# A change to a kernel

A Trainium2 kernel in raw Bass. Each change is traced through the code before it is run; then its result is given, and at the end why.

## The inputs

From the reference program:

~~~python
kernel_name = 'mk_adaln_attn_ffn_d1_seqx_r4_553b1d'
~~~

The reference program's inputs, by name, type and shape:

~~~text
x: float32 [8, 512, 256]
cond_1024: float32 [8, 256]
L0_cond_Wx: float32 [256, 256]
L0_cond_Wh: float32 [256, 256]
L0_cond_b: float32 [256]
L0_attn_A_log: float32 [64]
L0_attn_D: float32 [256]
L0_attn_C_re: float32 [256, 64]
L0_attn_C_im: float32 [256, 64]
L0_attn_log_dt: float32 [256]
L0_cond2_W_f: float32 [256, 256]
L0_cond2_b_f: float32 [256]
L0_cond2_W_i: float32 [256, 256]
L0_cond2_b_i: float32 [256]
L0_cond2_W_h: float32 [256, 256]
L0_cond2_b_h: float32 [256]
L0_ffn_router_w: float32 [256, 16]
L0_ffn_router_b: float32 [16]
L0_ffn_w_gate: float32 [16, 256, 352]
L0_ffn_w_up: float32 [16, 256, 352]
L0_ffn_w_down: float32 [16, 352, 256]
L0_ffn_sw_gate: float32 [256, 352]
L0_ffn_sw_up: float32 [256, 352]
L0_ffn_sw_down: float32 [352, 256]
~~~

## The kernel

This version passes the check below. Parts that the changes do not touch are left out, as marked.

~~~python
from contextlib import ExitStack
import concourse.bass as bass
from concourse import mybir
F32 = mybir.dt.float32
I32 = mybir.dt.int32
BF16 = mybir.dt.bfloat16
ACT = mybir.ActivationFunctionType
ALU = mybir.AluOpType
AX = mybir.AxisListType
P = 128
B, S, D = 8, 512, 256
C = D // P
TB = S // P
R = B * TB
Q = 32
J = P // Q
W = D // J
FILL = 256
G = 8
NST = 64
NH = NST // Q
NG = D // J
CG = 4
NCH = NG // CG
F = 352
FT = [(0, 128), (128, 128), (256, 96)]
NE, K = 16, 2
CAP = int(-(-1.25 * B * S * K // NE))
CT = CAP // P
HALF = CAP // 2
N = B * S
EPS = 1e-8
EARLY = 2
def build(nc, x_tok, x_steps, h0_rec, h0_gate, wx_d, wh_d, b_rec_d, a_bc_d, a_q_d, dt_bc_d, dt_q_d, c_q_d, d_k_d,
          gate_w, gate_b, router_w, router_b, sh_gate, sh_up, sh_down, ex_gate, ex_up, ex_down,
          ident_d, consts_d, iota_t_d, tri_d, resets_d, iota_e_d, out, stage):
    k_pad = nc.dram_tensor("k_pad", [D, 2 * P], F32).ap()
    slots_in = nc.dram_tensor("slots_in", [NE * CAP, D], F32).ap()
    slots_out = nc.dram_tensor("slots_out", [NE * CAP, D], F32).ap()
    with ExitStack() as ctx:
        def sb(name, shape, dt=F32):
            return ctx.enter_context(nc.sbuf_tensor(name, shape, dt))
        def sem(name):
            return ctx.enter_context(nc.semaphore(name))
        xtok = sb("xtok", [P, R, D])
        big = sb("big", [P, R * D])
        uT = big[:, :].rearrange("p (k t b) -> p k t b", k=C, b=B)
        hidT = big[:, :].rearrange("p (c r t) -> p c r t", c=C, t=P)
        tok = sb("tok", [P, R * D])
        u_tok = tok[:, :].rearrange("p (g j r) -> p g j r", j=J, r=R)
        hid_tok = tok[:, :].rearrange("p (r d) -> p r d", d=D)
        mid = sb("mid", [P, R * D])
        x1T = mid[:, :].rearrange("p (c r t) -> p c r t", c=C, t=P)
        arena = sb("arena", [P, 11776])
        wx = sb("wx", [P, C, D])
        wh = sb("wh", [P, C, D])
        brow = sb("brow", [1, D])
        h0r = sb("h0r", [P, C, B])
        h0g = sb("h0g", [P, C, B])
        a_bc = sb("a_bc", [P, NST])
        a_q = sb("a_q", [P, NH])
        dt_bc = sb("dt_bc", [P, NG, J])
        dt_q = sb("dt_q", [P, NG])
        c_q = sb("c_q", [P, NG, NH])
        d_k = sb("d_k", [P, NCH])
        dta_q = sb("dta_q", [P, NG, NH])
# ... lines 67 to 70 left out
        rb = sb("rb", [P, NE])
        ident = sb("ident", [P, P])
        consts = sb("consts", [P, 8])
        iota_t = sb("iota_t", [P, P])
# ... lines 75 to 80 left out
        hring = sb("hring", [P, 2 * G, C, B])
        def part(at, shape):
            n = 1
            for s in shape:
                n *= s
            v = arena[:, at:at + n]
            if len(shape) == 2:
                return v.rearrange("p (a b) -> p a b", a=shape[0])
            if len(shape) == 3:
                return v.rearrange("p (a b c) -> p a b c", a=shape[0], b=shape[1])
            if len(shape) == 4:
                return v.rearrange("p (a b c d) -> p a b c d", a=shape[0], b=shape[1], c=shape[2])
            return v
# ... lines 94 to 113 left out
        ssil = part(8000, [2, 512])
        xg = mid[:, 0:2560].rearrange("p (z t d) -> p z t d", z=2, t=CT)
        xgT = mid[:, 2560:3840].rearrange("p (c t) -> p c t", c=C)
        eact = mid[:, 3840:5760].rearrange("p (f t) -> p f t", f=3)
        esil = mid[:, 5760:6400].rearrange("p (z t) -> p z t", z=2)
# ... lines 119 to 122 left out
        NGB = 8
        gath = mid[:, 0:NGB * D].rearrange("p (z d) -> p z d", z=NGB)
        ps = ctx.enter_context(nc.psum_tensor("ps", [P, 8, 512], F32))
        names = """s_const s_x s_ps0 s_zero s_dtm s_dta s_lam s_kq s_kqe s_kc s_kmm s_kev s_sum s_zt s_h s_xdone s_hist
            s_utr s_uev s_ust s_pa s_pe s_qa s_qe s_tmm s_st s_xc s_qmm s_y s_ytr s_x1 s_c s_out
            s_x1tr s_x1ev s_gmm s_fic s_r s_ap s_ip s_new s_q s_w s_cs s_hid s_htr s_hev s_hadd s_lg s_lge s_ltr s_z s_e s_cnt s_rank s_idx
            s_sw s_smm s_ssil s_sact s_sdn s_sacc s_sc s_zf
            s_xtr s_xev s_emm s_esil s_eact s_edn s_eev s_comb""".split()
        sems = {n: sem(n) for n in names}
        (s_const, s_x, s_ps0, s_zero, s_dtm, s_dta, s_lam, s_kq, s_kqe, s_kc, s_kmm, s_kev, s_sum, s_zt, s_h, s_xdone, s_hist,
         s_utr, s_uev, s_ust, s_pa, s_pe, s_qa, s_qe, s_tmm, s_st, s_xc, s_qmm, s_y, s_ytr, s_x1, s_c, s_out,
         s_x1tr, s_x1ev, s_gmm, s_fic, s_r, s_ap, s_ip, s_new, s_q, s_w, s_cs, s_hid, s_htr, s_hev, s_hadd, s_lg, s_lge, s_ltr, s_z, s_e, s_cnt, s_rank, s_idx,
         s_sw, s_smm, s_ssil, s_sact, s_sdn, s_sacc, s_sc, s_zf,
         s_xtr, s_xev, s_emm, s_esil, s_eact, s_edn, s_eev, s_comb) = [sems[n] for n in names]
        s_xs = [sem("s_xs0"), sem("s_xs1")]
        s_kst = sem("s_kst")
        s_late = sem("s_late")
        s_t0 = [sem("s_t00"), sem("s_t01")]
        s_yst = [sem("s_yst0"), sem("s_yst1")]
        s_ew = [sem("s_ew0"), sem("s_ew1")]
        s_xg = [sem("s_xg0"), sem("s_xg1")]
        s_g = [sem(f"s_g{i}") for i in range(NGB)]
        block = ctx.enter_context(nc.Block())
        loads = ((wx, wx_d), (brow, b_rec_d), (tri, tri_d), (wh, wh_d), (h0r, h0_rec), (a_q, a_q_d), (dt_q, dt_q_d), (a_bc, a_bc_d),
                 (dt_bc, dt_bc_d), (c_q, c_q_d), (d_k, d_k_d), (consts, consts_d), (iota_t, iota_t_d))
        late = ((ident, ident_d), (h0g, h0_gate), (gw, gate_w), (gb, gate_b), (rw, router_w), (rb, router_b),
                (resets, resets_d), (iota_e, iota_e_d))
        LOADED, LATE = 16 * len(loads), 16 * len(late)
        @block.sync
        def _(sp):
            for z in range(2):
                sp.dma_start(xst[:, z], x_steps[z]).then_inc(s_xs[z], 16)
            for dst, src in loads:
                sp.dma_start(dst[:], src).then_inc(s_const, 16)
            sp.wait_ge(s_zero, 1)
            sp.dma_start(k_pad[:, 0:P].rearrange("(c p) t -> p c t", p=P), zero[:, 0:C * P].rearrange("p (c t) -> p c t", c=C)).then_inc(s_kst, 16)
            for dst, src in late:
                sp.dma_start(dst[:], src).then_inc(s_late, 16)
            sp.dma_start(xtok[:], x_tok).then_inc(s_x, 16)
            sp.wait_ge(s_kst, 16)
            kv = k_pad[:, P:2 * P].rearrange("(c q j) t -> j c q t", c=J, j=CG)
            def ahead(i, z):
                sp.wait_ge(s_xdone, 2 * i + z + 1)
                sp.dma_start(xst[:, z], x_steps[bass.ds(2 * i + 2 + z, 1)].rearrange("o p k t b -> (o p) k t b")).then_inc(s_xs[z], 16)
            with sp.Fori(0, NCH) as i:
                for z in range(2):
                    ahead(i, z)
                sp.wait_ge(s_kev, i + 1)
                for j in range(CG):
                    sp.dma_start(kv[j, :, bass.ds(i, 1)].rearrange("c q t -> (c q) t"), ksb[Q * j:Q * j + J]).then_inc(s_kst, 16)
            with sp.Fori(NCH, S // G // 2 - 1) as i:
                for z in range(2):
                    ahead(i, z)
            for e in range(NE):
                sp.dma_start(slots_in[e * CAP:(e + 1) * CAP].rearrange("(p t) d -> p (t d)", p=P), zero[:]).then_inc(s_zf, 16)
            sp.wait_ge(s_kst, 16 + 16 * CG * NCH)
            kt = bass.AP(k_pad.tensor, 1, [[1, P], [2 * P * NG, J], [2 * P, NG], [1, P]])
            def toeplitz(z, chunk):
                for g in range(CG):
                    sp.dma_start(tp[:, z, g, :, 0:P], kt[:, :, bass.ds(chunk * CG + g, 1), :].rearrange("p j o t -> p j (o t)")).then_inc(s_t0[z], 16)
            for z in range(2):
                toeplitz(z, z)
            with sp.Fori(1, NCH // 2) as i:
                for z in range(2):
                    sp.wait_ge(s_tmm, 2 * i + z - 1)
                    toeplitz(z, 2 * i + z)
            if stage == 1:
                sp.wait_ge(s_x1, NCH)
                sp.dma_start(out, xtok[:]).then_inc(s_out, 16)
                sp.wait_ge(s_out, 16)
                return
            if stage == 2:
                sp.wait_ge(s_hid, 2 * B)
                sp.dma_start(out.rearrange("p r d -> p (r d)"), big[:]).then_inc(s_out, 16)
                sp.wait_ge(s_out, 16)
                return
            sp.wait_ge(s_x1, NCH)
            sp.dma_start(swg, sh_gate).then_inc(s_sw, 16)
            sp.dma_start(swu, sh_up).then_inc(s_sw, 16)
            sp.dma_start(swd, sh_down).then_inc(s_sw, 16)
            def weights(z, e):
                sp.dma_start(ewg[:, z], ex_gate[bass.ds(e, 1)].rearrange("o p c f -> (o p) c f")).then_inc(s_ew[z], 16)
                sp.dma_start(ewu[:, z], ex_up[bass.ds(e, 1)].rearrange("o p c f -> (o p) c f")).then_inc(s_ew[z], 16)
                sp.dma_start(ewd[:, z], ex_down[bass.ds(e, 1)].rearrange("o p c f -> (o p) c f")).then_inc(s_ew[z], 16)
            def inputs(z, e):
                sp.dma_start(xg[:, z], slots_in[bass.ds(e * CAP, CAP)].rearrange("(t p) d -> p t d", p=P)).then_inc(s_xg[z], 16)
            sp.wait_ge(s_idx, 1)
            for z in range(2):
# ... lines 211 to 214 left out
            def results(z, e):
                sp.dma_start(slots_out[bass.ds(e * CAP, CAP)].rearrange("(t p) d -> p t d", p=P), yo[:, z]).then_inc(s_yst[z], 16)
            with sp.Fori(0, NE // 2 - 1) as i:
                for z in range(2):
                    sp.wait_ge(s_xtr, 6 * i + 3 * z + 3)
# ... lines 220 to 227 left out
            for r in range(R):
                sp.wait_ge(s_comb, 2 * r + 2)
                sp.dma_start(out[:, r], xtok[:, r]).then_inc(s_out, 16)
            sp.wait_ge(s_out, 16 * R)
        @block.gpsimd
        def _(pool):
            pool.memset(zero[:], 0.0).then_inc(s_zero, 1)
            def decay_args(z, chunk, done):
                d = dta_q[:, bass.ds(CG * chunk, CG), :].rearrange("p g h -> p (g h)")
                pool.tensor_tensor(qx[:, z], d.unsqueeze(2).to_broadcast([P, CG * NH, P]), iota_t[:].unsqueeze(1).to_broadcast([P, CG * NH, P]), ALU.mult).then_inc(done, 1)
            def power_args(z, chunk):
                pool.tensor_tensor(tp[:, z, :, :, P:P + NST].rearrange("p g j n -> p (g j) n"), dt_bc[:, bass.ds(CG * chunk, CG), :].rearrange("p g j -> p (g j)").unsqueeze(2).to_broadcast([P, CG * J, NST]),
                                   a_bc[:].unsqueeze(1).to_broadcast([P, CG * J, NST]), ALU.mult).then_inc(s_pa, 1)
            pool.wait_ge(s_const, LOADED)
            pool.wait_ge(s_dta, 1)
            decay_args(0, 0, s_kq)
            with pool.Fori(1, NCH) as i:
                pool.wait_ge(s_zero, 1)
                pool.wait_ge(s_kmm, i)
# ... lines 247 to 253 left out
            def conv_args(s, z):
                pool.wait_ge(s_zero, 1)
                pool.wait_ge(s_tmm, s + 1)
                power_args(z, s + 2)
                pool.wait_ge(s_zero, 1)
                pool.wait_ge(s_qmm, 2 * s + 2)
                decay_args(z, s + 2, s_qa)
            with pool.Fori(0, NCH // 2 - 1) as i:
                for z in range(2):
                    conv_args(2 * i + z, z)
            if stage == 1:
                return
            def gate_products(n, b, z, first):
                v = lambda m: gbuf[:, z, m]
                pool.wait_ge(s_zero, 1)
                pool.wait_ge(s_r, n + 1)
                pool.tensor_tensor(v(4), v(0), v(2), ALU.mult).then_inc(s_ap, 1)
                pool.tensor_tensor(v(5), v(1), v(2), ALU.mult).then_inc(s_ip, 1)
                if not first:
                    hidden_sum(n - 1, b - (1 - z), 1 - z)
                pool.wait_ge(s_zero, 1)
# ... lines 275 to 281 left out
            def hidden_sum(n, b, z):
                pool.wait_ge(s_zero, 1)
                pool.wait_ge(s_cs, n + 1)
                pool.tensor_tensor(hidT[:, z, bass.ds(TB * b, TB), :].rearrange("p r t -> p (r t)"), gbuf[:, z, 7], gbuf[:, z, 6], ALU.add).then_inc(s_hid, 1)
            for z in range(2):
                gate_products(z, 0, z, z == 0)
            with pool.Fori(1, B) as b:
                for z in range(2):
                    gate_products(2 * b + z, b, z, False)
            hidden_sum(2 * B - 1, B - 1, 1)
            if stage == 2:
                return
            for n in range(2 * B):
                b, c = n // 2, n % 2
                pool.wait_ge(s_hev, n + 1)
                pool.tensor_tensor(xtok[:, 4 * b:4 * b + 4, c * P:(c + 1) * P], xtok[:, 4 * b:4 * b + 4, c * P:(c + 1) * P],
                                   hid_tok[:, 4 * b:4 * b + 4, c * P:(c + 1) * P], ALU.add).then_inc(s_hadd, 1)
            for b in range(EARLY):
                for f, (f0, fw) in enumerate(FT):
                    nf = 3 * b + f
                    pool.wait_ge(s_ssil, nf + 1)
# ... lines 303 to 307 left out
            for r in range(R):
                for k in range(K):
                    pool.indirect_dma_start(out=slots_in[:, :], out_offset=bass.IndirectOffsetOnAxis(ap=idx[:, k, r:r + 1], axis=0),
                                            in_=hid_tok[:, r, :], in_offset=None, bounds_check=NE * CAP - 1, oob_is_err=False).then_inc(s_sc, 16)
            for z in range(2):
                pool.wait_ge(s_yst[z], 8 * NE)
# ... lines 314 to 320 left out
        def _(pe):
# ... lines 322 to 325 left out
            def keep_up(columns):
                nc.tensor.matmul(ps[:, 6, 0:columns], zero16[:, 0:P], zero16[:, 0:columns], start=True, stop=True)
            def kernel_sums():
                for h in range(NH):
                    for j in range(CG):
                        last = nc.tensor.matmul(ps[Q * j:Q * j + J, 2, 0:P], cblk[:, j, h], qx[:, 0, NH * j + h], start=h == 0, stop=h == NH - 1, tile_position=(0, Q * j))
                last.then_inc(s_kmm, 1)
            def xpart(bank, t):
                for k in range(C):
                    for j in range(J):
                        nc.tensor.matmul(ps[Q * j:Q * j + B, bank, t * W:(t + 1) * W], xst[:, bank, k, t], wx[:, k, j * W:(j + 1) * W],
                                         start=t == 0 and k == 0, stop=False, skip_group_check=True, tile_position=(0, Q * j))
                for j in range(J):
                    last = nc.tensor.matmul(ps[Q * j:Q * j + B, bank, t * W:(t + 1) * W], tri[0:1, 1, 0:B], brow[:, j * W:(j + 1) * W],
                                            start=False, stop=False, skip_group_check=True, tile_position=(0, Q * j))
                return last
# ... lines 342 to 344 left out
            last.then_inc(s_xdone, 1)
            def steps(i, bank, more, kernel):
                for t in range(G):
                    n = bank * G + t
# ... lines 349 to 354 left out
                    if more:
                        if t == 0:
                            pe.wait_ge(s_xs[1 - bank], 16 * i + 16 + 16 * bank)
                        last = xpart(1 - bank, t)
                        if t == G - 1:
# ... lines 360 to 366 left out
            IT = S // G // 2
# ... lines 368 to 375 left out
            pe.wait_ge(s_hist, 2 * IT)
            pe.wait_ge(s_late, LATE)
            n = 0
            for tb in range(TB):
                for k in range(C):
                    for bq in range(2):
                        if n >= 4:
                            pe.wait_ge(s_uev, n - 3)
                        for b in range(4):
                            last = nc.tensor.transpose(ps[:, 2 + n % 4, b * P:(b + 1) * P], uT[:, k, S - (tb + 1) * P:S - tb * P, 4 * bq + b], ident[:])
                        last.then_inc(s_utr, 1)
                        n += 1
            def own_block(s, z, wait):
# ... lines 389 to 391 left out
                for g in range(CG):
                    if wait and g % 2 == 0:
                        pe.wait_ge(s_y, 2 * s - 3 + g // 2)
                    o = (g % 2) * (P + NST)
                    for j in range(J):
                        last = nc.tensor.matmul(ps[Q * j:Q * j + Q, 2 * z + g // 2, o:o + P + NST], ust[:, z, g, j], tp[:, z, g, j],
                                                start=g % 2 == 0, stop=False, skip_group_check=True, tile_position=(0, Q * j))
                    if g < CG - 1:
                        keep_up(128)
                last.then_inc(s_tmm, 1)
                keep_up(128)
            def carried(s, z):
# ... lines 404 to 406 left out
                for g in range(CG):
                    o = (g % 2) * (P + NST)
                    for h in range(NH):
                        for j in range(J):
                            last = nc.tensor.matmul(ps[Q * j:Q * j + Q, 2 * z + g // 2, o:o + P], xc[Q * j:Q * j + Q, z, NH * g + h], qx[Q * j:Q * j + Q, z, NH * g + h],
                                                    start=False, stop=True, skip_group_check=True, tile_position=(Q * j, Q * j))
                    if g % 2 == 1:
                        last.then_inc(s_qmm, 1)
                    keep_up(128)
            def by_time(s, z, wait):
                pe.wait_ge(s_y, 2 * s + 2)
                if wait:
                    pe.wait_ge(s_x1, s - 1)
                for g in range(CG):
                    last = nc.tensor.transpose(ps[:, 4 + z, g * P:(g + 1) * P], ysb[:, z, g], ident[:])
                last.then_inc(s_ytr, 1)
                for _ in range(2):
                    keep_up(512)
            pe.wait_ge(s_uev, 16)
            own_block(0, 0, False)
            own_block(1, 1, False)
            carried(0, 0)
            for s in (2, 3):
                own_block(s, s % 2, True)
                carried(s - 1, 1 - s % 2)
                by_time(s - 2, s % 2, False)
            with pe.Fori(2, NCH // 2) as i:
                for z in range(2):
                    own_block(2 * i + z, z, True)
                    carried(2 * i + z - 1, 1 - z)
                    by_time(2 * i + z - 2, z, True)
            carried(NCH - 1, 1)
            by_time(NCH - 2, 0, True)
            by_time(NCH - 1, 1, True)
            if stage == 1:
                return
            def x1_turned(b):
                for c in range(C):
                    if b >= 3:
                        pe.wait_ge(s_hev, 2 * (b - 3) + c + 1)
                    elif b >= 1:
                        pe.wait_ge(s_x1ev, 2 * (b - 1) + c + 1)
                    for tb in range(TB):
                        last = nc.tensor.transpose(ps[:, 6 + c, tb * P:(tb + 1) * P], xtok[:, 4 * b + tb, c * P:(c + 1) * P], ident[:])
                    last.then_inc(s_x1tr, 1)
            def hid_turned(b):
                pe.wait_ge(s_hid, 2 * b + 2)
                for c in range(C):
                    pe.wait_ge(s_x1ev, min(2 * (b + 2) + c + 1, 2 * B))
                    if b >= B - 2:
                        pe.wait_ge(s_hev, 2 * (b - 1) + c + 1)
                    for tb in range(TB):
                        last = nc.tensor.transpose(ps[:, 6 + c, tb * P:(tb + 1) * P], hidT[:, c, 4 * b + tb, :], ident[:])
                    last.then_inc(s_htr, 1)
            pe.wait_ge(s_x1, NCH)
            x1_turned(0)
            for b in range(B):
# ... lines 464 to 466 left out
                for z in range(2):
                    if b >= 1:
                        pe.wait_ge(s_fic, 3 * (2 * b + z) - 3)
                    for q in range(3):
                        for c in range(C):
                            last = nc.tensor.matmul(ps[:, 3 * z + q, :], gw[:, q, c, z * P:(z + 1) * P], x1T[:, c, 4 * b:4 * b + 4, :].rearrange("p r t -> p (r t)"), start=c == 0, stop=c == C - 1)
                    last.then_inc(s_gmm, 1)
                if b >= 1:
# ... lines 475 to 479 left out
            for b in range(B):
                for c in range(C):
                    last = nc.tensor.matmul(ps[Q * (b % J):Q * (b % J) + NE, b // J, :].rearrange("p (r t) -> p r t", r=TB), rw[:, c], hidT[:, c, 4 * b:4 * b + 4, :],
                                            start=c == 0, stop=c == C - 1, tile_position=(0, Q * (b % J)))
            last.then_inc(s_lg, 1)
            pe.wait_ge(s_lge, 1)
            pe.wait_ge(s_hev, 2 * B)
            for q in range(2):
                for tb in range(TB):
                    last = nc.tensor.transpose(ps[:, 6 + q, tb * P:(tb + 1) * P], lgT[:, q, tb * P:(tb + 1) * P], ident[:])
            last.then_inc(s_ltr, 1)
            pe.wait_ge(s_sw, 48)
            nf = 0
            for b in range(B):
                for f, (f0, fw) in enumerate(FT):
                    if nf >= 2:
                        pe.wait_ge(s_sact, nf - 1)
                    for h, w in enumerate((swg, swu)):
                        for c in range(C):
                            last = nc.tensor.matmul(ps[0:fw, 2 * h + nf % 2, :], w[:, c, f0:f0 + fw], hidT[:, c, 4 * b:4 * b + 4, :].rearrange("p r t -> p (r t)"), start=c == 0, stop=c == C - 1)
                    last.then_inc(s_smm, 1)
                    nf += 1
                pe.wait_ge(s_sact, nf)
                if b >= 1:
                    pe.wait_ge(s_sacc, b)
                for tb in range(TB):
                    for f, (f0, fw) in enumerate(FT):
                        last = nc.tensor.matmul(ps[:, 4 + tb // 2, (tb % 2) * D:(tb % 2 + 1) * D], sact3[0:fw, f, tb * P:(tb + 1) * P], swd[0:fw, f], start=f == 0, stop=f == 2)
                last.then_inc(s_sdn, 1)
                if b == 0:
                    pe.wait_ge(s_cnt, 1)
                    for h in range(2):
                        last = nc.tensor.matmul(ps[:, 6 + h, :], tri[:, h], rt[:, 9], start=True, stop=True)
                    last.then_inc(s_rank, 1)
            def expert(i, z, first):
                pe.wait_ge(s_xg[z], 16 * i + 16)
                units = [[(0, t, t) for t in range(4)], [(1, t, t) for t in range(4)], [(0, 4, 0), (1, 4, 1)]]
                for u, tiles in enumerate(units):
                    if not (first and u < 2):
                        pe.wait_ge(s_xev, 6 * i + 3 * z + u - 1)
                    for c, t, at in tiles:
                        last = nc.tensor.transpose(ps[:, 6 + (z + u) % 2, at * P:(at + 1) * P], xg[:, z, t, c * P:(c + 1) * P], ident[:])
                    last.then_inc(s_xtr, 1)
                pe.wait_ge(s_xev, 6 * i + 3 * z + 3)
                pe.wait_ge(s_ew[z], 48 * i + 48)
                for m in range(6):
                    hf, f = m // 3, m % 3
                    f0, fw = FT[f]
                    if not (first and m < 2):
                        pe.wait_ge(s_eact, 12 * i + 6 * z + m - 1)
                    for h, w in enumerate((ewg, ewu)):
                        for c in range(C):
                            last = nc.tensor.matmul(ps[0:fw, 2 * h + m % 2, 0:HALF], w[:, z, c, f0:f0 + fw], xgT[:, c, hf * HALF:(hf + 1) * HALF], start=c == 0, stop=c == C - 1)
                    last.then_inc(s_emm, 1)
                pe.wait_ge(s_eact, 12 * i + 6 * z + 6)
                for t in range(CT):
                    if not (first and t < 2):
                        pe.wait_ge(s_eev, 10 * i + 5 * z + t - 1)
                    for f, (f0, fw) in enumerate(FT):
                        last = nc.tensor.matmul(ps[:, 4 + (z + t) % 2, 0:D], eact[0:fw, f, t * P:(t + 1) * P], ewd[0:fw, z, f], start=f == 0, stop=f == 2)
                    last.then_inc(s_edn, 1)
            expert(0, 0, True)
            expert(0, 1, False)
            with pe.Fori(1, NE // 2) as i:
                for z in range(2):
                    expert(i, z, False)
        @block.scalar
        def _(act):
            act.preload_act_table(ACT.Tanh)
            act.wait_ge(s_const, LOADED)
            nc.scalar.activation(a_bc[:], a_bc[:], ACT.Exp).then_inc(s_dtm, 1)
            nc.scalar.activation(a_q[:], a_q[:], ACT.Exp).then_inc(s_dtm, 1)
            nc.scalar.activation(dt_bc[:], dt_bc[:], ACT.Exp).then_inc(s_dtm, 1)
            nc.scalar.activation(dt_q[:], dt_q[:], ACT.Exp).then_inc(s_dtm, 1)
            act.wait_ge(s_dta, 1)
            nc.scalar.activation(lam[:], dta_q[:], ACT.Exp, scale=-float(P)).then_inc(s_lam, 1)
            def steps(i, kernel):
                for n in range(2 * G):
                    act.wait_ge(s_zt, 2 * G * i + n + 1)
                    nc.scalar.activation(hring[:, n], zt[:, n % 2].rearrange("p (k q) -> p k q", k=C)[:, :, 0:B], ACT.Tanh).then_inc(s_h, 1)
                    if kernel and 2 <= n < 2 + CG * NH:
                        if n == 2:
                            act.wait_ge(s_kq, i + 1)
                        last = nc.scalar.activation(qx[:, 0, n - 2], qx[:, 0, n - 2], ACT.Exp, scale=-1.0)
                        if n == 1 + CG * NH:
                            last.then_inc(s_kqe, 1)
            with act.Fori(0, NCH) as i:
                steps(i, True)
            with act.Fori(NCH, S // G // 2) as i:
                steps(i, False)
            def powers(s, z):
                act.wait_ge(s_pa, s + 1)
                nc.scalar.activation(tp[:, z, :, :, P:P + NST], tp[:, z, :, :, P:P + NST], ACT.Exp, scale=consts[:, 4:5]).then_inc(s_pe, 1)
            def decays(s, z):
                act.wait_ge(s_qa, s + 1)
                nc.scalar.activation(qx[:, z], qx[:, z], ACT.Exp, scale=-1.0).then_inc(s_qe, 1)
            def sums_out(s, z, wait):
                if wait:
                    act.wait_ge(s_ytr, s - 1)
                for hb in range(2):
                    act.wait_ge(s_qmm, 2 * s + hb + 1)
                    nc.scalar.activation(ysb[:, z, 2 * hb:2 * hb + 2], ps[:, 2 * z + hb, 0:2 * (P + NST)].rearrange("p (g t) -> p g t", g=2)[:, :, 0:P], ACT.Copy).then_inc(s_y, 1)
# ... lines 582 to 584 left out
            for s in range(2):
                sums_out(s, s, False)
                powers(s + 2, s)
                decays(s + 2, s)
            with act.Fori(1, NCH // 2 - 1) as i:
                for z in range(2):
                    sums_out(2 * i + z, z, True)
                    powers(2 * i + z + 2, z)
                    decays(2 * i + z + 2, z)
            for z in range(2):
                sums_out(NCH - 2 + z, z, True)
            if stage == 1:
                return
            act.preload_act_table(ACT.Sigmoid)
            def x1_out(b):
                for c in range(C):
                    act.wait_ge(s_zero, 1)
                    act.wait_ge(s_x1tr, 2 * b + c + 1)
                    nc.scalar.activation(x1T[:, c, bass.ds(TB * b, TB), :], ps[:, 6 + c, :].rearrange("p (r t) -> p r t", r=TB), ACT.Copy).then_inc(s_x1ev, 1)
            def gates(n, z, wait):
                act.wait_ge(s_gmm, n + 1)
                if wait:
                    act.wait_ge(s_new, n - 1)
                for q, function in enumerate((ACT.Sigmoid, ACT.Sigmoid, ACT.Identity)):
                    nc.scalar.activation(gbuf[:, z, q if q < 2 else 3], ps[:, 3 * z + q, :], function, bias=gb[:, q, z:z + 1]).then_inc(s_fic, 1)
            def hid_out(b):
                for c in range(C):
                    act.wait_ge(s_zero, 1)
                    act.wait_ge(s_htr, 2 * b + c + 1)
                    nc.scalar.activation(hid_tok[:, bass.ds(TB * b, TB), c * P:(c + 1) * P], ps[:, 6 + c, :].rearrange("p (r d) -> p r d", r=TB), ACT.Copy).then_inc(s_hev, 1)
            x1_out(0)
            x1_out(1)
            for z in range(2):
                gates(z, z, False)
            with act.Fori(1, B - 1) as b:
                x1_out(b + 1)
                for z in range(2):
                    gates(2 * b + z, z, True)
                hid_out(b - 1)
            for z in range(2):
                gates(2 * B - 2 + z, z, True)
            hid_out(B - 2)
            hid_out(B - 1)
# ... lines 628 to 635 left out
            for nf in range(3 * B):
# ... lines 637 to 643 left out
                silu.then_inc(s_ssil, 1)
            def expert(i, z, first):
                for m in range(6):
                    fw = FT[m % 3][1]
                    act.wait_ge(s_emm, 12 * i + 6 * z + m + 1)
                    if not (first and m < 2):
                        act.wait_ge(s_eact, 12 * i + 6 * z + m - 1)
                    nc.scalar.activation(esil[0:fw, m % 2], ps[0:fw, m % 2, 0:HALF], ACT.Silu).then_inc(s_esil, 1)
                for t in range(CT):
                    act.wait_ge(s_edn, 10 * i + 5 * z + t + 1)
                    if t == 0 and not first_two(i, z, first):
                        act.wait_ge(s_yst[z], 16 * i)
                    nc.scalar.activation(yo[:, z, t], ps[:, 4 + (z + t) % 2, 0:D], ACT.Copy).then_inc(s_eev, 1)
            def first_two(i, z, first):
                return isinstance(i, int) and i == 0
            expert(0, 0, True)
            expert(0, 1, False)
            with act.Fori(1, NE // 2) as i:
                for z in range(2):
                    expert(i, z, False)
        @block.vector
        def _(dve):
            chain = [0]
            def link(ins):
                ins.then_inc(s_c, 1)
                chain[0] = chain[0] + 1
                dve.wait_ge(s_c, chain[0])
# ... lines 671 to 676 left out
            def kernel_states(i):
                c = c_q[:, bass.ds(CG * i, CG), :].rearrange("p g h -> p (g h)")
                nc.vector.tensor_tensor(cblk.rearrange("p g h j -> p (g h) j"), c.unsqueeze(2).to_broadcast([P, CG * NH, J]), consts[:, 0:J].unsqueeze(1).to_broadcast([P, CG * NH, J]), ALU.mult).then_inc(s_kc, 1)
            def kernel_out(i):
                dve.wait_ge(s_kmm, i + 1)
                dve.wait_ge(s_kst, 16 * CG * i + 16)
                nc.vector.tensor_scalar(ksb[:, 1:P], ps[:, 2, 1:P], 1.0, None, ALU.mult)
                nc.vector.tensor_tensor(ksb[:, 0:1], ps[:, 2, 0:1], d_k[:, bass.ds(i, 1)], ALU.add).then_inc(s_kev, 1)
            IT = S // G // 2
            def keep(i, half):
                dve.wait_ge(s_h, 2 * G * i + G * half + G + 1)
                nc.vector.tensor_scalar(uT[:, :, bass.ds(i * (-2 * G) + (S - G - G * half), G), :], hring[:, G * half:G * half + G][:, ::-1].rearrange("p t k b -> p k t b"), 1.0, None, ALU.mult).then_inc(s_hist, 1)
            def turn(i, n):
                dve.wait_ge(s_sum, 2 * G * i + n + 1)
                bank, t = n // G, n % G
                nc.vector.transpose(zt[:, n % 2], ps[:, bank, t * W:(t + 1) * W]).then_inc(s_zt, 1)
            def steps(i, kernel):
                for n in range(2 * G):
                    turn(i, n)
                    if n == G:
                        keep(i, 0)
                    if kernel and n == 4:
                        kernel_states(i)
                    if kernel and n == 13:
                        kernel_out(i)
                keep(i, 1)
# ... lines 703 to 716 left out
            def states(z, chunk):
                nc.vector.tensor_scalar(ust[:, z].rearrange("p g j r -> p (g j r)"), u_tok[:, bass.ds(CG * chunk, CG)].rearrange("p g j r -> p (g j r)"), 1.0, None, ALU.mult).then_inc(s_ust, 1)
# ... lines 719 to 731 left out
            def add_x(chunk, z):
                dve.wait_ge(s_ytr, chunk + 1)
                for j in range(J):
                    xv = xtok[:, :, bass.ds(NG * j + CG * chunk, CG)].rearrange("p r g -> p g r")
                    last = nc.vector.tensor_tensor(xv, ps[:, 4 + z, :].rearrange("p (g j r) -> p j g r", g=CG, j=J)[:, j], xv, ALU.add)
                last.then_inc(s_x1, 1)
            dve.wait_ge(s_uev, 16)
            dve.wait_ge(s_x, 16)
            PER = 5
            base = chain[0]
# ... lines 742 to 746 left out
            assert chain[0] == base + 2 * PER
            with dve.Fori(1, NCH // 2 - 1) as i:
                chain[0] = i * (2 * PER) + base
                for z in range(2):
# ... lines 751 to 762 left out
            def sums(n, z):
                dve.wait_ge(s_w, n + 1)
                nc.vector.tensor_tensor_scan(gbuf[:, z, 7], gbuf[:, z, 5], zeros, 0.0, ALU.add, ALU.add).then_inc(s_cs, 1)
            def gate(n, b, z, first):
                v = lambda m: gbuf[:, z, m]
                dve.wait_ge(s_fic, 3 * n + 2)
                link(nc.vector.scalar_tensor_tensor(v(2), v(0), EPS, v(1), ALU.add, ALU.add))
                nc.vector.reciprocal(v(2), v(2)).then_inc(s_r, 1)
                if not first:
                    sums(n - 1, 1 - z)
                dve.wait_ge(s_ap, n + 1)
                link(nc.vector.tensor_scalar(v(4), v(4), EPS, None, ALU.add))
                nc.vector.tensor_tensor_scan(v(7)[:, ::-1], v(4)[:, ::-1], zeros, 1.0, ALU.mult, ALU.add).then_inc(s_q, 1)
                nc.vector.tensor_tensor_scan(v(6), v(4), zeros, h0g[:, z, bass.ds(b, 1)], ALU.mult, ALU.add)
            base = chain[0]
            for z in range(2):
                gate(z, 0, z, z == 0)
            with dve.Fori(1, B) as b:
                chain[0] = b * 4 + base
                for z in range(2):
                    gate(2 * b + z, b, z, False)
            chain[0] = base + 4 * B
            sums(2 * B - 1, 1)
            if stage == 2:
                return
            def shared_sum(b):
                dve.wait_ge(s_sdn, b + 1)
                dve.wait_ge(s_hadd, 2 * b + 2)
                for q in range(2):
                    last = nc.vector.tensor_tensor(xtok[:, 4 * b + 2 * q:4 * b + 2 * q + 2, :], ps[:, 4 + q, :].rearrange("p (r d) -> p r d", r=2), xtok[:, 4 * b + 2 * q:4 * b + 2 * q + 2, :], ALU.add)
                last.then_inc(s_sacc, 1)
            v = lambda m: rt[:, m].rearrange("p (r e) -> p r e", e=NE)
# ... lines 795 to 809 left out
            for k in range(K):
                p, val, at, eq, oh = 2 + 4 * k, 3 + k, 5 + k, 3, 4 + k
                if k == 1:
                    link(nc.vector.scalar_tensor_tensor(v(p), v(4), -4.0, v(2), ALU.mult, ALU.add))
                link(nc.vector.tensor_reduce(row(val), v(p), AX.X, ALU.max))
                link(nc.vector.tensor_tensor(v(eq), v(p), wide(val), ALU.is_equal))
                link(nc.vector.scalar_tensor_tensor(v(eq), v(eq), -float(NE), each(iota_e[:, 0]), ALU.mult, ALU.add))
                link(nc.vector.tensor_reduce(row(at), v(eq), AX.X, ALU.min))
                link(nc.vector.tensor_tensor(v(oh), each(iota_e[:, 1]), wide(at), ALU.is_equal))
            nc.vector.tensor_tensor(v(9), v(4), v(5), ALU.add).then_inc(s_cnt, 1)
            shared_sum(0)
            dve.wait_ge(s_rank, 1)
            by_e = lambda m: rt[:, m].rearrange("p (e r) -> p e r", r=R)
            link(nc.vector.tensor_copy(by_e(7), ps[:, 7, :].rearrange("p (r e) -> p e r", e=NE)))
            link(nc.vector.tensor_tensor_scan(rt[:, 8], resets[:].rearrange("p e r -> p (e r)"), rt[:, 7], 0.0, ALU.mult, ALU.add))
            link(nc.vector.tensor_tensor(rt[:, 8], rt[:, 8], rt[:, 7], ALU.subtract))
            link(nc.vector.tensor_tensor(v(3), ps[:, 6, :].rearrange("p (r e) -> p r e", e=NE), by_e(8).rearrange("p e r -> p r e"), ALU.add))
            for k in range(K):
                link(nc.vector.tensor_tensor(v(10 + k), v(4 + k), v(3), ALU.mult))
                link(nc.vector.tensor_reduce(row(7 + k), v(10 + k), AX.X, ALU.add))
                link(nc.vector.tensor_scalar(row(9), row(7 + k), float(CAP), None, ALU.is_lt))
                nc.vector.tensor_scalar(row(10), row(7 + k), float(CAP - 1), float(NE * CAP), ALU.min, ALU.add)
                link(nc.vector.tensor_tensor(row(11 + k), row(3), row(4), ALU.add))
                link(nc.vector.tensor_scalar(row(11 + k), row(11 + k), 1e-9, None, ALU.add))
                link(nc.vector.reciprocal(row(11 + k), row(11 + k)))
                link(nc.vector.tensor_tensor(row(11 + k), row(11 + k), row(3 + k), ALU.mult))
                link(nc.vector.tensor_tensor(wt[:, k], row(11 + k), row(9), ALU.mult))
                link(nc.vector.scalar_tensor_tensor(row(13), row(5 + k), float(CAP), row(10), ALU.mult, ALU.add))
                nc.vector.tensor_copy(idx[:, 2 + k], row(13))
                link(nc.vector.tensor_scalar(row(14), row(9), -float(2 * NE * CAP), float(2 * NE * CAP), ALU.mult, ALU.add))
                link(nc.vector.tensor_tensor(row(15), row(14), row(13), ALU.add))
                last = nc.vector.tensor_copy(idx[:, k], row(15))
            last.then_inc(s_idx, 1)
            for b in range(1, B):
                if b >= EARLY:
                    for f, (f0, fw) in enumerate(FT):
                        nf = 3 * b + f
                        dve.wait_ge(s_ssil, nf + 1)
                        dve.wait_ge(s_sdn, b)
                        nc.vector.tensor_tensor(sact3[0:fw, f], ssil[0:fw, nf % 2], ps[0:fw, 2 + nf % 2, :], ALU.mult).then_inc(s_sact, 1)
                shared_sum(b)
            def expert(i, z, first):
                for u in range(3):
                    dve.wait_ge(s_xtr, 6 * i + 3 * z + u + 1)
                    if u == 0 and not first:
                        dve.wait_ge(s_emm, 12 * i + 6 * z)
                    pv = ps[:, 6 + (z + u) % 2]
                    if u < 2:
                        ins = nc.vector.tensor_copy(xgT[:, u, 0:4 * P], pv)
                    else:
                        ins = nc.vector.tensor_copy(xgT[:, :, 4 * P:5 * P], pv[:, 0:2 * P].rearrange("p (c t) -> p c t", c=C))
                    ins.then_inc(s_xev, 1)
                for m in range(6):
                    hf, f = m // 3, m % 3
                    fw = FT[f][1]
                    dve.wait_ge(s_esil, 12 * i + 6 * z + m + 1)
                    if m == 0 and not first:
                        dve.wait_ge(s_edn, 10 * i + 5 * z)
                    nc.vector.tensor_tensor(eact[0:fw, f, hf * HALF:(hf + 1) * HALF], esil[0:fw, m % 2], ps[0:fw, 2 + m % 2, 0:HALF], ALU.mult).then_inc(s_eact, 1)
            expert(0, 0, True)
            expert(0, 1, False)
            with dve.Fori(1, NE // 2) as i:
                for z in range(2):
                    expert(i, z, False)
            for n in range(K * R):
                r, k = n // 2, n % 2
                dve.wait_ge(s_g[n % NGB], 16 * (n // NGB) + 16)
                if k == 1:
                    dve.wait_ge(s_comb, n)
                nc.vector.scalar_tensor_tensor(xtok[:, r], gath[:, n % NGB], wt[:, k, r:r + 1], xtok[:, r], ALU.mult, ALU.add).then_inc(s_comb, 1)
STAGE = 0
def kernel(x, cond_1024, L0_cond_Wx, L0_cond_Wh, L0_cond_b, L0_attn_A_log, L0_attn_D, L0_attn_C_re, L0_attn_C_im,
           L0_attn_log_dt, L0_cond2_W_f, L0_cond2_b_f, L0_cond2_W_i, L0_cond2_b_i, L0_cond2_W_h, L0_cond2_b_h,
           L0_ffn_router_w, L0_ffn_router_b, L0_ffn_w_gate, L0_ffn_w_up, L0_ffn_w_down, L0_ffn_sw_gate,
           L0_ffn_sw_up, L0_ffn_sw_down):
    import numpy as np
    import concourse.bacc as bacc
    from concourse.bass_utils import run_bass_kernel_spmd
    f32 = np.float32
    def rows(w):
        return np.asarray(w).reshape(C, P, -1).transpose(1, 0, 2)
    def rec(w):
        return np.asarray(w).reshape(J, C, Q, -1).transpose(0, 2, 1, 3).reshape(P, C, -1)
    def down(w):
        w = np.asarray(w)
        w = np.concatenate([w, np.zeros((3 * P - F, D), f32)])
        return w.reshape(3, P, D).transpose(1, 0, 2)
    x = np.asarray(x)
    cond = np.asarray(cond_1024)
    a_log, c_re, dt = np.asarray(L0_attn_A_log), np.asarray(L0_attn_C_re), np.asarray(L0_attn_log_dt)
    d_k = np.zeros((J, Q, NCH), f32)
    d_k[:, :J] = np.asarray(L0_attn_D).reshape(J, NCH, CG).transpose(2, 0, 1)
    consts = np.zeros((P, 8), f32)
    consts[np.arange(P), np.arange(P) // Q] = 1
    consts[:, 4] = -(np.arange(P) + 1)
    resets = np.ones((P, NE, R), f32)
    resets[:, :, 0] = 0
    iota_e = np.stack([np.arange(NE), np.arange(NE) - NE]).astype(f32)
    tri = np.stack([np.triu(np.ones((P, P)), 1), np.ones((P, P))], 1).astype(f32)
    arrays = {
        "x_tok": x.reshape(B, TB, P, D).transpose(2, 0, 1, 3).reshape(P, R, D),
        "x_steps": x.reshape(B, S // G, G, C, P).transpose(1, 4, 3, 2, 0),
        "h0_rec": rec(cond.T),
# ... lines 913 to 917 left out
        "a_q": np.tile(a_log.reshape(NH, Q).T, (J, 1)),
# ... lines 919 to 931 left out
        "ex_down": np.stack([down(w) for w in np.asarray(L0_ffn_w_down)]),
        "ident": np.eye(P, dtype=f32),
        "consts": consts,
        "iota_t": np.broadcast_to(np.arange(P, dtype=f32), (P, P)),
# ... lines 936 to 939 left out
    arrays = {"in_" + n: np.ascontiguousarray(a) for n, a in arrays.items()}
    nc = bacc.Bacc("TRN2", target_bir_lowering=False, num_devices=1)
    args = [nc.dram_tensor(n, a.shape, mybir.dt.from_np(a.dtype), kind="ExternalInput").ap() for n, a in arrays.items()]
    out = nc.dram_tensor("out", [P, R, D], F32, kind="ExternalOutput").ap()
# ... lines 944 to 949 left out
~~~

## The check

Each version is built for the chip and then run in the instruction-level simulator with its race detector on. The run must end, and the outputs must be finite and agree with the reference within bounds. A version can fail by a data race, a semaphore race, a deadlock, NaN or inf, wrong values, a read of memory that it has not written, or a refusal by the build. The simulator fills memory that was never written with NaN and refuses most reads of bytes that still belong to an earlier tile.

## Change 1, to the kernel above

~~~diff
--- before.py
+++ after.py
@@ -30,6 +30,7 @@
 HALF = CAP // 2
 N = B * S
 EPS = 1e-8
+TURNS = [[(0, t, 6, t) for t in range(4)], [(1, t, 7, t) for t in range(4)], [(c, 4, 4, 2 + c) for c in range(2)]]
 EARLY = 2
 def build(nc, x_tok, x_steps, h0_rec, h0_gate, wx_d, wh_d, b_rec_d, a_bc_d, a_q_d, dt_bc_d, dt_q_d, c_q_d, d_k_d,
           gate_w, gate_b, router_w, router_b, sh_gate, sh_up, sh_down, ex_gate, ex_up, ex_down,
@@ -156,9 +157,6 @@
                 sp.dma_start(dst[:], src).then_inc(s_const, 16)
             sp.wait_ge(s_zero, 1)
             sp.dma_start(k_pad[:, 0:P].rearrange("(c p) t -> p c t", p=P), zero[:, 0:C * P].rearrange("p (c t) -> p c t", c=C)).then_inc(s_kst, 16)
-            for dst, src in late:
-                sp.dma_start(dst[:], src).then_inc(s_late, 16)
-            sp.dma_start(xtok[:], x_tok).then_inc(s_x, 16)
             sp.wait_ge(s_kst, 16)
             kv = k_pad[:, P:2 * P].rearrange("(c q j) t -> j c q t", c=J, j=CG)
             def ahead(i, z):
@@ -170,6 +168,9 @@
                 sp.wait_ge(s_kev, i + 1)
                 for j in range(CG):
                     sp.dma_start(kv[j, :, bass.ds(i, 1)].rearrange("c q t -> (c q) t"), ksb[Q * j:Q * j + J]).then_inc(s_kst, 16)
+            for dst, src in late:
+                sp.dma_start(dst[:], src).then_inc(s_late, 16)
+            sp.dma_start(xtok[:], x_tok).then_inc(s_x, 16)
             with sp.Fori(NCH, S // G // 2 - 1) as i:
                 for z in range(2):
                     ahead(i, z)
@@ -511,15 +512,13 @@
                     for h in range(2):
                         last = nc.tensor.matmul(ps[:, 6 + h, :], tri[:, h], rt[:, 9], start=True, stop=True)
                     last.then_inc(s_rank, 1)
-            def expert(i, z, first):
+            def inputs_turned(i, z):
                 pe.wait_ge(s_xg[z], 16 * i + 16)
-                units = [[(0, t, t) for t in range(4)], [(1, t, t) for t in range(4)], [(0, 4, 0), (1, 4, 1)]]
-                for u, tiles in enumerate(units):
-                    if not (first and u < 2):
-                        pe.wait_ge(s_xev, 6 * i + 3 * z + u - 1)
-                    for c, t, at in tiles:
-                        last = nc.tensor.transpose(ps[:, 6 + (z + u) % 2, at * P:(at + 1) * P], xg[:, z, t, c * P:(c + 1) * P], ident[:])
+                for tiles in TURNS:
+                    for c, t, bank, at in tiles:
+                        last = nc.tensor.transpose(ps[:, bank, at * P:(at + 1) * P], xg[:, z, t, c * P:(c + 1) * P], ident[:])
                     last.then_inc(s_xtr, 1)
+            def expert(i, z, first, more):
                 pe.wait_ge(s_xev, 6 * i + 3 * z + 3)
                 pe.wait_ge(s_ew[z], 48 * i + 48)
                 for m in range(6):
@@ -531,18 +530,23 @@
                         for c in range(C):
                             last = nc.tensor.matmul(ps[0:fw, 2 * h + m % 2, 0:HALF], w[:, z, c, f0:f0 + fw], xgT[:, c, hf * HALF:(hf + 1) * HALF], start=c == 0, stop=c == C - 1)
                     last.then_inc(s_emm, 1)
-                pe.wait_ge(s_eact, 12 * i + 6 * z + 6)
+                if more:
+                    inputs_turned(i + z, 1 - z)
                 for t in range(CT):
+                    pe.wait_ge(s_eact, 12 * i + 6 * z + (3 if (t + 1) * P <= HALF else 6))
                     if not (first and t < 2):
                         pe.wait_ge(s_eev, 10 * i + 5 * z + t - 1)
                     for f, (f0, fw) in enumerate(FT):
                         last = nc.tensor.matmul(ps[:, 4 + (z + t) % 2, 0:D], eact[0:fw, f, t * P:(t + 1) * P], ewd[0:fw, z, f], start=f == 0, stop=f == 2)
                     last.then_inc(s_edn, 1)
-            expert(0, 0, True)
-            expert(0, 1, False)
-            with pe.Fori(1, NE // 2) as i:
-                for z in range(2):
-                    expert(i, z, False)
+            inputs_turned(0, 0)
+            for z in range(2):
+                expert(0, z, z == 0, True)
+            with pe.Fori(1, NE // 2 - 1) as i:
+                for z in range(2):
+                    expert(i, z, False, True)
+            for z in range(2):
+                expert(NE // 2 - 1, z, False, z == 0)
         @block.scalar
         def _(act):
             act.preload_act_table(ACT.Tanh)
@@ -848,17 +852,19 @@
                         dve.wait_ge(s_sdn, b)
                         nc.vector.tensor_tensor(sact3[0:fw, f], ssil[0:fw, nf % 2], ps[0:fw, 2 + nf % 2, :], ALU.mult).then_inc(s_sact, 1)
                 shared_sum(b)
-            def expert(i, z, first):
-                for u in range(3):
+            def inputs_out(i, z, first):
+                for u, tiles in enumerate(TURNS):
                     dve.wait_ge(s_xtr, 6 * i + 3 * z + u + 1)
                     if u == 0 and not first:
                         dve.wait_ge(s_emm, 12 * i + 6 * z)
-                    pv = ps[:, 6 + (z + u) % 2]
+                    c, t, bank, at = tiles[0]
+                    n = len(tiles)
                     if u < 2:
-                        ins = nc.vector.tensor_copy(xgT[:, u, 0:4 * P], pv)
+                        ins = nc.vector.tensor_copy(xgT[:, u, 0:n * P], ps[:, bank, 0:n * P])
                     else:
-                        ins = nc.vector.tensor_copy(xgT[:, :, 4 * P:5 * P], pv[:, 0:2 * P].rearrange("p (c t) -> p c t", c=C))
+                        ins = nc.vector.tensor_copy(xgT[:, :, t * P:(t + 1) * P], ps[:, bank, at * P:(at + n) * P].rearrange("p (c t) -> p c t", c=C))
                     ins.then_inc(s_xev, 1)
+            def expert(i, z, first, more):
                 for m in range(6):
                     hf, f = m // 3, m % 3
                     fw = FT[f][1]
@@ -866,11 +872,16 @@
                     if m == 0 and not first:
                         dve.wait_ge(s_edn, 10 * i + 5 * z)
                     nc.vector.tensor_tensor(eact[0:fw, f, hf * HALF:(hf + 1) * HALF], esil[0:fw, m % 2], ps[0:fw, 2 + m % 2, 0:HALF], ALU.mult).then_inc(s_eact, 1)
-            expert(0, 0, True)
-            expert(0, 1, False)
-            with dve.Fori(1, NE // 2) as i:
-                for z in range(2):
-                    expert(i, z, False)
+                if more:
+                    inputs_out(i + z, 1 - z, False)
+            inputs_out(0, 0, True)
+            for z in range(2):
+                expert(0, z, z == 0, True)
+            with dve.Fori(1, NE // 2 - 1) as i:
+                for z in range(2):
+                    expert(i, z, False, True)
+            for z in range(2):
+                expert(NE // 2 - 1, z, False, z == 0)
             for n in range(K * R):
                 r, k = n // 2, n % 2
                 dve.wait_ge(s_g[n % NGB], 16 * (n // NGB) + 16)
~~~

### Trace

1. Hunks in order.
- `TURNS` is new: unit 0 to bank 6 columns 0-511, unit 1 to bank 7, and unit 2 to bank 4 slots 2 and 3, columns 256-511.
- The sync queue's `late` loads and the `xtok` load move behind the first `Fori` (`s_late`, `s_x`).
- On the PE, `inputs_turned` is split out of `expert` and loses its `s_xev` waits. It runs one expert ahead, between the gate/up matmuls and the down matmuls.
- The `s_eact` wait goes inside the `t` loop with value 3 or 6.
- The PE loop is peeled at both ends.
- On DVE, `inputs_out` is split out the same way, reads the `TURNS` banks, and its loop is peeled.

2. Late loads. Question: does anyone need them earlier? The printed PE code waits `s_late` for `LATE` only after `s_hist`, and `add_x` comes after `s_x >= 16`. The sync queue reaches the moved loads after `s_kev` 16, which DVE raises inside the recurrence without needing `ident` or `xtok`. The next x_steps loads are issued in the second loop, behind these loads, but no wait on these loads separates them. So there is delay at most and no cycle. Both semaphores still reach the same totals, 128 and 16.

3. Counts of `s_xtr`. Calls run (0,0), (0,1), (1,0), and so on. From `expert(i, 0)` comes `inputs_turned(i, 1)`, and from `expert(i, 1)` comes `inputs_turned(i + 1, 0)`. In the middle, i=3, z=1 gives (4,0), with `s_xg[0] >= 80`. At the end, `expert(7, 0)` turns (7,1) and `expert(7, 1)` turns nothing. That makes 16 calls and 48 increments. DVE waits `6*i+3*z+u+1` in the same order: 1..3, 4..6, up to 48. The counts agree.

4. Cycle check. `inputs_turned(1, 0)` needs the second load of slot 0, which the sync queue issues after `s_xtr >= 3`; that is reached at the first call. Lines 220 to 227 are left out, so the sync queue's other waits there are not judged. Between PE and DVE, the transposes need no `s_xev`, and DVE's `inputs_out` follows its six products, whose `s_esil` comes from matmuls queued ahead of the transposes. No cycle shows.

5. `xgT` reuse. `inputs_out` for (0,1) waits `s_emm >= 6`, that is, all readers of expert 0. For (1,0) it waits 12. The PE's next `expert` waits `s_xev` 6 and 9. This is closed both ways.

6. Banks 6 and 7 without the removed `s_xev` waits. Before (0,1) is turned, `expert(0, 0)` has passed `s_xev >= 3`, so DVE's reads of (0,0) are complete. Before (0,0) is turned, banks 6 and 7 hold the ranks. DVE reads them before `s_idx`, and the sync queue loads `xg` only after `pe`'s counterpart line `sp.wait_ge(s_idx, 1)`. The line that closes it is that `s_idx` wait followed by `s_xg`.

7. Early down product. For t=0 and 1 the columns end at 128 and 256, both within `HALF` = 320 (CAP = 640). Half 0 is complete at count 3. t=2 ends at 384 and waits for 6. The next overwrite of `eact` waits `s_edn`. Values are covered.

8. Bank 4 at the first call. Question: who last used columns 256-511 before `inputs_turned(0, 0)`? In the shared expert the PE writes `ps[:, 4 + tb // 2, (tb % 2) * D:...]`, so tb=1 fills bank 4 columns 256-511. DVE reads all 512 columns in `shared_sum`: `ps[:, 4 + q, :]`, then raises `s_sacc`. The PE's wait is `pe.wait_ge(s_sacc, b)` for b >= 1. At b=7 it demands 7, meaning the read for b=6. The read for b=7 raises `s_sacc` to 8, and nothing on the PE waits for 8.

9. The next PE wait after the b=7 down product is `pe.wait_ge(s_xg[0], 16)`. That load depends on `s_idx`, which DVE raises before its `for b in range(1, B)` loop, and on whatever lines 211 to 214 add; these are left out. The scatter itself reads `hid_tok` and `idx` and needs no shared sum of b=7. So on the printed lines `s_xg[0]` may be satisfied before `shared_sum(7)` runs. The transposes to banks 6 and 7 cover only part of DVE's time: `shared_sum(7)` first waits `s_sdn >= 8`, then reads bank 4. Unit 2 writes (c=0 and 1, slots 2 and 3) exactly the bytes DVE reads for r = 4b+1.

10. Did the old code have the order? Its transposes used banks 6 and 7 only, and its first write to bank 4, the t=0 down product, came after `s_eact >= 6`. DVE raises that after all `shared_sum` calls. The new unit 2 precedes every `s_eact` wait, so that edge no longer protects bank 4. The write is unordered against a DVE read of the same bytes.

11. Bank 4 in steady state. For z=0 the down products t=0, 2 and 4 write bank 4 columns 0-255. They wait `s_eact` and `s_eev` and never `s_xev`. After its sixth product DVE copies units 0 and 1, then reads bank 4 columns 256-511 for (i,1). At i=0, t=2 is released by `s_eact >= 6` and `s_eev >= 1`, just as DVE starts those copies. ACT's `yo` copy also reads bank 4 then, with no tie to DVE. The Trainium skill's PSUM page says that two engines in the same bank and quadrant collide even at disjoint columns, reads against reads included, and that the chip does not arbitrate. Here all four quadrants are shared.

12. The transpose against ACT's earlier read of bank 4. Turning (1,0) follows `s_eact >= 10` at m=5 of `expert(0, 1)`. Those products need Silu results that ACT issues after the five `yo` copies, and the skill's TensorE page gives ACT a strict FIFO queue. This place is tied down, unlike steps 9 and 11.

13. Legality of the new operands. PE fp32 transposes write 128 columns inside one bank; the DVE copy reads one PSUM input `[P, 2, 128]` and writes SBUF. Both are legal. `n`, `t`, `at` and `bank` are bound before use, and bank 4 columns 256-511 are written before DVE reads them, under `s_xtr`.

14. Weighing. The first fault met is unit 2 of `inputs_turned(0, 0)` overwriting bank 4 against the unguarded read in `shared_sum(7)`. The second is the bank 4 sharing among PE, DVE and ACT during every expert. Both are missing orders, so the race detector should report before any value comparison. The remaining doubt is whether an unseen line at 211 to 214 ties the load to the last shared sum, and whether bank sharing is then reported. A data race is the forecast.

Verdict before the run: it fails with a data race (chance of passing: 6 in 100).

### Result

The version failed with a data race.

~~~text
PsumBankConflict: PSUM bank conflict (core 0): DVE READ(ps) and the earlier PE WRITE(ps) both use PSUM bank 4, partitions 0-31, and nothing orders them: the earlier instruction is PE instruction #12388 and engine DVE is only synchronized with PE instructions through #12378.
Prior Instruction I-3394 :  PE Matmult out=[dt.float32@ps_set+2432:[[4096, 128], [1, 128]]] in=[dt.float32@ident_set:[[128, 128], [1, 128]], dt.float32@mid_set+1152:[[8192, 128], [1, 128]]] start_tensor_calc=True stop_tensor_calc=True is_transpose=True tile_size=(128, 128) tile_position=(0, 0)  update:S[s_xtr]++1
Current Instruction I-5299 : DVE TensorTensor wait:S[s_hadd]>=16 out=[dt.float32@xtok_set+7168:[[8192, 128], [1, 512]]] in=[dt.float32@ps_set+2048:[[4096, 128], [1, 512]], dt.float32@xtok_set+7168:[[8192, 128], [1, 512]]] op=AluOpType.add 
~~~

## Trying a fix

Steps 8 to 10 found it: `ps_set+2432` is bank 4 slot 3, written by unit 2 of `inputs_turned(0, 0)`; `xtok_set+7168` is r = 28, read in `shared_sum(7)`. Step 11's sharing needs mending too, so unit 2 must leave bank 4 instead of merely awaiting `s_sacc`.

~~~diff
--- before.py
+++ after.py
@@ -31,5 +31,5 @@
 N = B * S
 EPS = 1e-8
-TURNS = [[(0, t, 6, t) for t in range(4)], [(1, t, 7, t) for t in range(4)], [(c, 4, 4, 2 + c) for c in range(2)]]
+TURNS = [[(0, t, 6, t) for t in range(4)], [(1, t, 7, t) for t in range(4)], [(c, 4, 6, c) for c in range(2)]]
 EARLY = 2
 def build(nc, x_tok, x_steps, h0_rec, h0_gate, wx_d, wh_d, b_rec_d, a_bc_d, a_q_d, dt_bc_d, dt_q_d, c_q_d, d_k_d,
@@ -513,8 +513,11 @@
                         last = nc.tensor.matmul(ps[:, 6 + h, :], tri[:, h], rt[:, 9], start=True, stop=True)
                     last.then_inc(s_rank, 1)
-            def inputs_turned(i, z):
-                pe.wait_ge(s_xg[z], 16 * i + 16)
-                for tiles in TURNS:
-                    for c, t, bank, at in tiles:
+            def inputs_turned(i, z, units):
+                for u in units:
+                    if u == 0:
+                        pe.wait_ge(s_xg[z], 16 * i + 16)
+                    if u == 2:
+                        pe.wait_ge(s_xev, 6 * i + 3 * z + 1)
+                    for c, t, bank, at in TURNS[u]:
                         last = nc.tensor.transpose(ps[:, bank, at * P:(at + 1) * P], xg[:, z, t, c * P:(c + 1) * P], ident[:])
                     last.then_inc(s_xtr, 1)
@@ -532,5 +535,5 @@
                     last.then_inc(s_emm, 1)
                 if more:
-                    inputs_turned(i + z, 1 - z)
+                    inputs_turned(i + z, 1 - z, (0, 1))
                 for t in range(CT):
                     pe.wait_ge(s_eact, 12 * i + 6 * z + (3 if (t + 1) * P <= HALF else 6))
@@ -540,5 +543,7 @@
                         last = nc.tensor.matmul(ps[:, 4 + (z + t) % 2, 0:D], eact[0:fw, f, t * P:(t + 1) * P], ewd[0:fw, z, f], start=f == 0, stop=f == 2)
                     last.then_inc(s_edn, 1)
-            inputs_turned(0, 0)
+                if more:
+                    inputs_turned(i + z, 1 - z, (2,))
+            inputs_turned(0, 0, (0, 1, 2))
             for z in range(2):
                 expert(0, z, z == 0, True)
~~~

Unit 2 now reuses bank 6 after `s_xev` counts the copy of unit 0, so bank 4 keeps only the down products and their `yo` copies. Units 0 and 1 stay ahead of the down products; unit 2 follows them, so its wait cannot hold them back. The `s_xtr` total stays 48. DVE needs no down product of the current expert before copying unit 0, and those of earlier experts stand ahead on the PE, so no cycle shows. The left-out sync waits are the main remaining risk. Chance of passing: 86 in 100.

The patched version passed the check.

The run confirms that unit 2 in bank 6, behind `s_xev`, removes the reported conflict; on a chip the patched version was not run. The patch cures the fault, step 11's sharing included, though no failing run showed that part alone. It gives up part of the change: after the first call, unit 2 follows all five down products of an expert, so only units 0 and 1 are turned ahead of them.

## Why change 1 failed

The rule is that the accesses of two engines to one PSUM bank in a shared quadrant, reads against reads included, must be ordered by a wait or a chain of waits. In the passing kernel the first write to bank 4 after the shared expert was the experts' t=0 down product behind `s_eact` 6, later than every `shared_sum`.

A chip could be harmed too: nothing stops the write from replacing sums not yet read, and the Trainium skill's PSUM page says that two engines in one bank and quadrant at the same time collide without arbitration.

The trace in hindsight. Steps 8 to 10 decided it and hold. The result settles the doubt about the left-out sync lines before the expert loads: whatever they hold, they gave DVE's last shared sum no order against the write, and the checker does report it. Step 11's second fault, bank 4 shared by PE, DVE and ACT during the experts, is not named by the message and was not run alone; the patched version lacks it, since its unit 2 stays in bank 6. Step 14 places that sharing in every expert, which is one too many: `expert(7, 1)` turns nothing, as step 3 found. Steps 4 and 9 rested partly on left-out lines, and both said so.

To carry over. When a PSUM write is hoisted or given another bank, list the other engines' accesses to that bank and quadrant before and after it, and find the wait, or the chain of waits, that orders each, the final loop trip included. A wait for `b` inside the loop covers only the trips through b-1.
